# A change to a kernel

A Trainium2 kernel in raw Bass. Each change is traced through the code before it is run; then its result is given, and at the end why.

## The inputs

From the reference program:

~~~python
kernel_name = 'mk_lm_tower_d1_tok_ids1024_r4_81226e'
~~~

The reference program's inputs, by name, type and shape:

~~~text
x: int32 [32, 512]
L0_tok_weight: float32 [50257, 256]
L0_tok_keep_mask: float32 [50257, 1]
L0_attn_in_proj_w: float32 [768, 256]
L0_attn_conv_w: float32 [512, 1, 4]
L0_attn_conv_b: float32 [512]
L0_attn_x_proj_w: float32 [128, 512]
L0_attn_dt_proj_w: float32 [512, 512]
L0_attn_dt_proj_b: float32 [512]
L0_attn_A_log: float32 [512, 64]
L0_attn_D: float32 [512]
L0_attn_out_proj_w: float32 [256, 512]
L0_ffn_weight: float32 [256, 256]
L0_ffn_bias: float32 [256]
~~~

## The kernel

This version passes the check below. Parts that the changes do not touch are left out, as marked.

~~~python
from contextlib import ExitStack
import math
import concourse.bass as bass
from concourse import mybir
F32 = mybir.dt.float32
F32R = mybir.dt.float32r
F8 = mybir.dt.float8e4
I32 = mybir.dt.int32
ALU = mybir.AluOpType
ACT = mybir.ActivationFunctionType
AX = mybir.AxisListType
P = 128
LN_EPS = 1e-5
DECAY = 0.9
BLOCK = 32
FP6_MAX = 7.5
SCALE_FLOOR = 1e-30
OUT_SCALE = 0.25 * 0.1
TO_F8 = 2.0 ** -6
NUDGE = 2.0 ** -20
def lm_tower_kernel(nc, x, table, in_wT, conv_w, conv_b, dt_wT, dt_b, out_wT, ffn_w, ffn_b, turned, out):
    NSEQ, _, C = x.shape
    T = C * P
    D = table.shape[1] - 1
    DI = dt_wT.shape[0]
    TAPS = conv_w.shape[2]
    M = DI // P
    KD = D // P
    NB = D // BLOCK
    RING = 4
    assert T == 512 and KD == 2 and M == 4 and C == 4 and TAPS == 4 and NSEQ % RING == 0
    out_rows = out.rearrange("s (c p) d -> s p c d", p=P)
    with ExitStack() as ctx:
        def sb(name, shape, dt=F32):
            return ctx.enter_context(nc.sbuf_tensor(name, shape, dt))
        def psum(name, shape):
            return ctx.enter_context(nc.psum_tensor(name, shape, F32))
        def sem(name):
            return ctx.enter_context(nc.semaphore(name))
# ... lines 40 to 43 left out
        bias = sb("bias", [P, D])
# ... lines 45 to 48 left out
        ident = sb("ident", [P, P])
        decay = sb("decay", [P, T])
        neg_half = sb("neg_half", [P, C])
        ids = sb("ids", [P, 2, C], I32)
        rows = sb("rows", [P, RING, C, D + 1])
        h = rows[:, :, :, 0:D]
        n1 = sb("n1", [P, C, D])
# ... lines 56 to 68 left out
        turned_n = nc.dram_tensor("turned_n", (P, C * D), F32, kind="Internal").ap()
        xT_hi, xT_lo = sb("xT_hi", [P, KD, T], F32R), sb("xT_lo", [P, KD, T], F32R)
        stats1, stats2 = sb("stats1", [P, C, 6]), sb("stats2", [P, C, 6])
        mv1, mv2 = sb("mv1", [P, C, 2]), sb("mv2", [P, C, 2])
        ve1, ve2 = sb("ve1", [P, C]), sb("ve2", [P, C])
        nm1, nm2 = sb("nm1", [P, C]), sb("nm2", [P, C])
        rstd1, rstd2 = sb("rstd1", [P, C]), sb("rstd2", [P, C])
        nmr1, nmr2 = sb("nmr1", [P, C]), sb("nmr2", [P, C])
        amax, bscale, brecip = sb("amax", [P, C * NB]), sb("bscale", [P, C * NB]), sb("brecip", [P, C * NB])
        in_stage = g[:].rearrange("p m t -> p (m t)")[:, 0:KD * (DI + D)].rearrange("p (k o) -> p k o", k=KD)
# ... lines 79 to 87 left out
        Q = P // BLOCK
# ... lines 89 to 101 left out
        zeroed, ident_ready, const_ready = sem("zeroed"), sem("ident_ready"), sem("const_ready")
# ... lines 103 to 105 left out
        gate_b_ready = sem("gate_b_ready")
        ffn_step, ffn_t_psum, ffn_hi_ready, ffn_lo_ready = (
            sem(n) for n in ("ffn_step", "ffn_t_psum", "ffn_hi_ready", "ffn_lo_ready"))
        ids_loaded = [sem(f"ids_loaded{b}") for b in range(2)]
        gathered = [sem(f"gathered{b}") for b in range(RING)]
        stored = [sem(f"stored{b}") for b in range(2)]
        GATHERS = C * 16
        h_ready, bn1_done, aggr1_done, var1_ready, rstd1_ready, nmr1_ready, n1_ready, t1_psum = (
            sem(n) for n in ("h_ready", "bn1_done", "aggr1_done", "var1_ready", "rstd1_ready", "nmr1_ready",
                             "n1_ready", "t1_psum"))
        h_chunk, n1_chunk = sem("h_chunk"), sem("n1_chunk")
        nT_hi_ready, nT_lo_ready = sem("nT_hi_ready"), sem("nT_lo_ready")
        u_psum = [sem(f"u_psum{m}") for m in range(M)]
        tap3_done = [sem(f"tap3_done{m}") for m in range(M)]
        tap2_done = [sem(f"tap2_done{m}") for m in range(M)]
# ... lines 121 to 130 left out
        scan_ready = [sem(f"scan_ready{d}") for d in range(KD)]
        m_psum = [sem(f"m_psum{b}") for b in range(2)]
        h2_ready = [sem(f"h2_ready{b}") for b in range(2)]
        bn2_done, aggr2_done, var2_ready, rstd2_ready, nmr2_ready, n2_ready = (
            sem(n) for n in ("bn2_done", "aggr2_done", "var2_ready", "rstd2_ready", "nmr2_ready", "n2_ready"))
        amax_ready, bscale_ready, brecip_ready, q_ready, xd_ready, t2_psum = (
            sem(n) for n in ("amax_ready", "bscale_ready", "brecip_ready", "q_ready", "xd_ready", "t2_psum"))
        xb_ready = sem("xb_ready")
        turned_written, xT_loaded = sem("turned_written"), sem("xT_loaded")
        n_turned, n_written, nT_loaded = (sem(n) for n in ("n_turned", "n_written", "nT_loaded"))
        xT_hi_ready, xT_lo_ready = sem("xT_hi_ready"), sem("xT_lo_ready")
        bias_added, f_psum, result_ready = sem("bias_added"), sem("f_psum"), sem("result_ready")
        def f32(ap):
            return ap.bitcast(F32)
        def flat(ap):
            return ap.rearrange("p k t -> p (k t)")
        def by_token(xT_part):
            return flat(xT_part).rearrange("p (m a i) -> p m a i", a=Q, i=BLOCK)
        def later(v):
            return not isinstance(v, int) or v > 0
        class Step:
            def __init__(self, s, r, turn):
# ... lines 153 to 157 left out
                self.tail = not known or 0 <= s - 2 < NSEQ
                self.front = not known or s + 1 < NSEQ
                self.early = not known or s + 2 < NSEQ
                self.gather = not known or 0 <= s and s + 2 < NSEQ
                self.load = not known or 0 <= s and s + 3 < NSEQ
                self.first = known and s == 0
                self.second = known and s == 1
                self.by_block = not known or s - 1 < NSEQ - 2
                self.back_parts = (0, 1) if known and s - 1 == NSEQ - 1 else (None,)
                self.tail_parts = (0, 1) if known and s - 2 == NSEQ - 1 else (None,)
            def ring(self, k):
                return (self.r + k) % RING, self.turn + (self.r + k) // RING + 1
            def pair(self, k):
                return 2 * self.turn + (self.r + k) // 2 + 1
        def span(part):
            return slice(0, C) if part is None else slice(part * C // 2, (part + 1) * C // 2)
        def token_span(part):
            return slice(span(part).start * P, span(part).stop * P)
        def block_span(part):
            return slice(span(part).start * NB, span(part).stop * NB)
        def linear_psum(st):
            return psZ_chunks if st.back and not st.main else psO
        def turned_by_pe(s, part):
            return s - (NSEQ - 2) + 1 + (part or 0)
# ... lines 182 to 185 left out
        lead_in = Step(-1, -1 % RING, -1)
# ... lines 187 to 198 left out
        def _(sp):
            sp.dma_start(ids[:, 0, :], x[0]).then_inc(ids_loaded[0], 16)
            sp.dma_start(in_stage, in_wT.rearrange("(k p) o -> p k o", p=P)).then_inc(in_loaded, 16)
            sp.dma_start(ids[:, 1, :], x[1]).then_inc(ids_loaded[1], 16)
            sp.dma_start(fw, ffn_w.rearrange("(t p) k -> p t k", p=P)).then_inc(ffn_loaded, 16)
            sp.wait_ge(gathered[0], GATHERS)
            sp.dma_start(dt_stage[:], dt_wT.rearrange("(k p) o -> p k o", p=P)).then_inc(dt_loaded, 16)
            sp.dma_start(ow_stage[:], out_wT.rearrange("(k p) o -> p k o", p=P)).then_inc(ow_loaded, 16)
            sp.dma_start(cw[:], conv_w).then_inc(small_loaded, 16)
            sp.dma_start(cb[:], conv_b).then_inc(small_loaded, 16)
            sp.dma_start(dtb[:], dt_b).then_inc(small_loaded, 16)
            sp.dma_start(bias[:], ffn_b.partition_broadcast(P)).then_inc(bias_loaded, 16)
            sp.dma_start(ids[:, 0, :], x[2]).then_inc(ids_loaded[0], 16)
            def step(st):
                s = st.s
                if st.tail and st.main:
                    sp.wait_ge(xb_ready, s - 1)
                    sp.dma_start(turned, xb[:]).then_inc(turned_written, 16)
                    sp.wait_ge(turned_written, 16 * (s - 1))
                    for q in range(Q):
                        blocks = turned.rearrange("(a j) (q n) -> q j a n", a=Q, q=Q)[q]
                        sp.dma_start(xT[q * BLOCK:(q + 1) * BLOCK, :].rearrange("j (a n) -> j a n", a=Q),
                                     blocks).then_inc(xT_loaded, 16)
                if st.front:
                    sp.wait_ge(nT_lo_ready, s + 1)
                    sp.wait_ge(n_turned, s + 1)
                    sp.dma_start(turned_n, nb_blocks[:]).then_inc(n_written, 16)
                    sp.wait_ge(n_written, 16 * (s + 1))
                    for q in range(Q):
                        blocks = turned_n.rearrange("(a j) (q n) -> q j a n", a=Q, q=Q)[q]
                        sp.dma_start(nT[q * BLOCK:(q + 1) * BLOCK, :].rearrange("j (a n) -> j a n", a=Q),
                                     blocks).then_inc(nT_loaded, 16)
                if st.load:
                    ring, turn = st.ring(1)
                    sp.wait_ge(gathered[ring], GATHERS * turn)
                    sp.dma_start(ids[:, st.nb, :], x[s + 3]).then_inc(ids_loaded[st.nb], 16)
                if st.tail:
                    for part in st.tail_parts:
                        sp.wait_ge(result_ready, s - 1 + (part or 0))
                        sp.dma_start(out_rows[s - 2][:, span(part)],
                                     h2[:, st.b, span(part)]).then_inc(stored[st.b], 16)
            steps(sp, step)
            sp.wait_ge(stored[0], 16 * (NSEQ // 2))
            sp.wait_ge(stored[1], 16 * (NSEQ // 2 + 1))
        @block.gpsimd
        def _(pool):
            pool.memset(ident[:], 0.0).then_inc(zeroed, 1)
            pool.memset(decay[:], DECAY).then_inc(const_ready, 1)
            pool.memset(neg_half[:], -0.5).then_inc(const_ready, 1)
            pool.wait_ge(zeroed, 1)
            pool.affine_select(out=ident[:], in_=ident[:], compare_op=ALU.not_equal, fill=1.0, base=0,
                               pattern=[[-1, P]], channel_multiplier=1).then_inc(ident_ready, 1)
            def gather(b, ring, chunks):
                for c in chunks:
                    at = bass.IndirectOffsetOnAxis(ap=ids[:, b, c:c + 1], axis=0)
                    pool.indirect_dma_start(out=rows[:, ring, c, :], out_offset=None, in_=table,
                                            in_offset=at).then_inc(gathered[ring], 16)
            for n in range(2):
                pool.wait_ge(ids_loaded[n], 16)
                gather(n, n, range(C))
            pool.wait_ge(const_ready, 2)
            def step(st):
                s = st.s
                def split_g(m, s):
                    pool.wait_ge(g_hi_ready[m], s + 1)
                    if m == 0 and later(s):
                        pool.wait_ge(o_psum[1], s)
                    pool.tensor_tensor(g_lo[:, m, :], g[:, m, :], f32(g_hi[:, m, :]),
                                       ALU.subtract).then_inc(g_lo_ready[m], 1)
                def split_u(m):
                    pool.wait_ge(u_hi_ready[m], s + 1)
                    if m == 0 and later(s):
                        pool.wait_ge(z_psum[M - 1], s)
                    pool.tensor_tensor(u_lo[:, m, :], u[:, m, :], f32(u_hi[:, m, :]),
                                       ALU.subtract).then_inc(u_lo_ready[m], 1)
                def inverse_root1():
                    pool.wait_ge(var1_ready, s + 2)
                    if later(s + 1):
                        pool.wait_ge(n1_ready, s + 1)
                    pool.tensor_tensor(rstd1[:], ve1[:], neg_half[:], ALU.pow).then_inc(rstd1_ready, 1)
                    pool.wait_ge(rstd1_ready, s + 2)
                    pool.tensor_tensor(nmr1[:], nm1[:], rstd1[:], ALU.mult).then_inc(nmr1_ready, 1)
                def inverse_root2(part):
                    cs = span(part)
                    pool.wait_ge(var2_ready, s + (part or 0))
                    if later(s - 1):
                        pool.wait_ge(n2_ready, s - 1)
                    pool.tensor_tensor(rstd2[:, cs], ve2[:, cs], neg_half[:, cs],
                                       ALU.pow).then_inc(rstd2_ready, 1)
                    pool.wait_ge(rstd2_ready, s + (part or 0))
                    pool.tensor_tensor(nmr2[:, cs], nm2[:, cs], rstd2[:, cs], ALU.mult).then_inc(nmr2_ready, 1)
                def add_bias():
                    for part in st.tail_parts:
                        pool.wait_ge(n2_ready, s - 1 + (part or 0))
                        cs = h2[:, st.b, span(part)]
                        pool.tensor_tensor(cs, cs, bias[:].unsqueeze(1).to_broadcast([P, cs.shape[1], D]),
                                           ALU.add).then_inc(bias_added, 1)
                def split_xT():
                    pool.wait_ge(xT_hi_ready, s - 1)
                    pool.tensor_tensor(by_token(xT_lo[:]), xT_by_token, f32(by_token(xT_hi[:])),
                                       ALU.subtract).then_inc(xT_lo_ready, 1)
# ... lines 300 to 304 left out
                        for part in st.back_parts:
                            inverse_root2(part)
                    return
                if st.gather:
                    pool.wait_ge(ids_loaded[st.b], 16 * st.pair(2))
                    if later(s - 1):
                        pool.wait_ge(h2_ready[1], s - 1)
                if st.front:
                    inverse_root1()
                if st.back:
                    split_g(M - 1, s - 1)
                if st.gather:
                    gather(st.b, st.ring(2)[0], (0, 1))
                if st.main:
                    split_u(0)
                    split_u(1)
                if st.gather:
                    gather(st.b, st.ring(2)[0], (2, 3))
                if st.tail:
                    add_bias()
                if st.main:
                    split_u(2)
                    split_u(3)
                if st.tail:
                    split_xT()
                if st.back:
                    inverse_root2(None)
                if st.main:
                    split_g(0, s)
                    split_g(1, s)
                    split_g(2, s)
            step(lead_in)
            pool.wait_ge(dt_hi_ready, 1)
            pool.tensor_tensor(dt_lo[:], dt_stage[:], f32(dt_hi[:]), ALU.subtract).then_inc(dt_lo_ready, 1)
# ... lines 339 to 341 left out
        def _(act):
# ... lines 343 to 353 left out
            def step(st):
                s, nb = st.s, st.nb
                def first_tap(m):
                    act.wait_ge(u_psum[m], s + 1)
                    if later(s):
                        act.wait_ge(gated[m], s)
                    act.activation(u[:, m, :], u_psum_tile(st, m), ACT.Identity, bias=cb[:, m:m + 1],
                                   scale=cw[:, m, TAPS - 1:TAPS]).then_inc(tap3_done[m], 1)
                def split_u(m):
                    act.wait_ge(u_ready[m], s + 1)
                    if m == 0 and later(s):
                        act.wait_ge(z_psum[M - 1], s)
                    act.activation(u_hi[:, m, :], u[:, m, :], ACT.Copy).then_inc(u_hi_ready[m], 1)
                def tanh(m):
                    act.wait_ge(z_psum[m], s + 1)
                    act.activation(psZ[:, m % 2, :], psZ[:, m % 2, :], ACT.Tanh, bias=gate_b[:, m:m + 1],
                                   scale=0.5).then_inc(tanh_ready[m], 1)
                def split_g(m, s=s):
                    act.wait_ge(gated[m], s + 1)
                    if m == 0 and later(s):
                        act.wait_ge(o_psum[1], s)
                    act.activation(g_hi[:, m, :], g[:, m, :], ACT.Copy).then_inc(g_hi_ready[m], 1)
                def mask_rows(ahead):
                    ring, turn = st.ring(ahead)
                    act.wait_ge(gathered[ring], GATHERS * turn)
                    for c in range(C):
                        ins = act.activation(h[:, ring, c, :], h[:, ring, c, :], ACT.Copy,
                                             scale=rows[:, ring, c, D:D + 1])
                        if ahead == 1 and c < C - 1:
                            ins.then_inc(h_chunk, 1)
                    ins.then_inc(h_ready, 1)
                def normalise1():
                    ring = st.ring(1)[0]
                    act.wait_ge(nmr1_ready, s + 2)
                    if st.first:
                        act.wait_ge(t1_psum, 1)
                    elif st is not lead_in:
                        act.wait_ge(n_turned, s)
                    for c in range(C):
                        to, h_c = n1[:, c, :], h[:, ring, c, :]
                        if st is not lead_in:
                            to, h_c = n1_blocks[:, :, :, c, :], h_c.rearrange("p (k q j) -> p k q j", k=KD, q=Q)
                        ins = act.activation(to, h_c, ACT.Identity, bias=nmr1[:, c:c + 1],
                                             scale=rstd1[:, c:c + 1])
                        if st is lead_in and c < C - 1:
                            ins.then_inc(n1_chunk, 1)
                    ins.then_inc(n1_ready, 1)
                def normalise2(part):
                    act.wait_ge(nmr2_ready, s + (part or 0))
                    if later(s - 1):
                        act.wait_ge(q_ready, s - 1)
                    for c in range(C)[span(part)]:
                        if st.by_block:
                            to = n2_blocks[:, :, :, c, :]
                            h2_c = h2[:, nb, c, :].rearrange("p (k q j) -> p k q j", k=KD, q=Q)
                        else:
                            to, h2_c = n2[:, c, :], h2[:, nb, c, :]
                        ins = act.activation(to, h2_c, ACT.Identity, bias=nmr2[:, c:c + 1],
                                             scale=rstd2[:, c:c + 1])
                    ins.then_inc(n2_ready, 1)
                def split_xT():
                    if st.main:
                        act.wait_ge(xT_loaded, Q * 16 * (s - 1))
                        act.activation(by_token(xT_hi[:]), xT_by_token, ACT.Copy).then_inc(xT_hi_ready, 1)
                        return
                    for part in st.tail_parts:
                        act.wait_ge(t2_psum, turned_by_pe(s - 2, part))
                        t = token_span(part)
                        act.activation(xT_hi[:, :, t], xd_psum(part)[:, :, t], ACT.Copy).then_inc(xT_hi_ready, 1)
                def split_nT():
                    if st is lead_in:
                        act.wait_ge(t1_psum, 1)
                        act.activation(nT_hi[:, nb], psT[:], ACT.Copy).then_inc(nT_hi_ready, 1)
                        return
                    act.wait_ge(nT_loaded, Q * 16 * (s + 1))
                    if later(s):
                        act.wait_ge(m_psum[1], s)
                    act.activation(by_token(nT_hi[:, nb]), nT_by_token, ACT.Copy).then_inc(nT_hi_ready, 1)
                if st is lead_in:
                    mask_rows(1)
                    normalise1()
                    split_nT()
                    mask_rows(2)
                    return
                if not st.main:
                    if st.back:
# ... lines 440 to 451 left out
                if st.first:
                    first_tap(2)
                    first_tap(3)
                if st.front:
                    normalise1()
                split_u(0)
                split_u(1)
                if not st.first:
                    first_tap(2)
                    first_tap(3)
                split_u(2)
                if st.tail:
                    split_xT()
                split_u(3)
                if st.early:
                    mask_rows(2)
                if st.front:
                    split_nT()
                tanh(0)
                tanh(1)
                if st.back:
                    normalise2(None)
# ... lines 474 to 486 left out
        def _(dve):
            def blocks(ap):
                return ap.rearrange("p c (b k) -> p (c b) k", k=BLOCK)
            def spread(ap):
                return ap.unsqueeze(2).to_broadcast([P, ap.shape[1], BLOCK])
# ... lines 492 to 524 left out
            def choose_weight():
                dve.wait_ge(ffn_step, 11)
                dve.tensor_tensor(fd, fd, fabove, ALU.mult).then_inc(ffn_step, 1)
                dve.wait_ge(ffn_step, 12)
                dve.tensor_tensor(fq_low, fq_low, fd, ALU.add).then_inc(ffn_step, 1)
                dve.wait_ge(ffn_step, 13)
                dve.scalar_tensor_tensor(blocks(fw), blocks(fq_low), 1.0 / TO_F8, spread(bscale[:, 0:nw]),
                                         ALU.mult, ALU.mult).then_inc(ffn_step, 1)
# ... lines 533 to 535 left out
            def step(st):
                s, nb = st.s, st.nb
                taps_done = [0] * M
                def convolve(*order):
                    done = (tap3_done, tap2_done, tap1_done, u_ready)
                    for m in order:
                        taps_done[m] += 1
                        back = taps_done[m]
                        dve.wait_ge(done[back - 1][m], s + 1)
                        dve.scalar_tensor_tensor(u[:, m, back:T], u_psum_tile(st, m)[:, 0:T - back],
                                                 cw[:, m, TAPS - 1 - back:TAPS - back], u[:, m, back:T],
                                                 ALU.mult, ALU.add).then_inc(done[back][m], 1)
# ... lines 548 to 554 left out
                def statistics2(half):
                    dve.wait_ge(h2_ready[half], s)
                    for c in range(C)[span(half)]:
                        ins = dve.bn_stats(stats2[:, c, :], h2[:, nb, c, :])
                    if half == 1 or st.back_parts[0] is not None:
                        ins.then_inc(bn2_done, 1)
                def variance2(part):
                    dve.wait_ge(const_ready, 2)
                    dve.wait_ge(bn2_done, s + (part or 0))
                    for c in range(C)[span(part)]:
                        ins = dve.bn_aggr(mv2[:, c, :], stats2[:, c, :])
                    ins.then_inc(aggr2_done, 1)
                    dve.wait_ge(aggr2_done, s + (part or 0))
                    dve.tensor_scalar(nm2[:, span(part)], mv2[:, span(part), 0], -1.0, None, ALU.mult)
                    dve.tensor_scalar(ve2[:, span(part)], mv2[:, span(part), 1], LN_EPS, None,
                                      ALU.add).then_inc(var2_ready, 1)
                def block_max(part):
                    dve.wait_ge(n2_ready, s + (part or 0))
                    dve.tensor_reduce(amax[:, block_span(part)], blocks(n2[:, span(part)]), AX.X, ALU.max,
                                      apply_absolute_value=True).then_inc(amax_ready, 1)
                def block_scale(part):
                    bs = block_span(part)
                    dve.wait_ge(amax_ready, s + (part or 0))
                    dve.tensor_scalar(bscale[:, bs], amax[:, bs], 1.0 / FP6_MAX, SCALE_FLOOR, ALU.mult,
                                      ALU.max).then_inc(bscale_ready, 1)
                def inverse_scale(part):
                    bs = block_span(part)
                    if not st.main:
                        dve.wait_ge(t2_psum, turned_by_pe(s - 2, None))
                    dve.wait_ge(bscale_ready, s + (part or 0))
                    dve.reciprocal(brecip[:, bs], bscale[:, bs]).then_inc(brecip_ready, 1)
                def round_to_grid(part):
                    bs = block_span(part)
                    dve.wait_ge(const_ready, 2)
                    dve.wait_ge(brecip_ready, s + (part or 0))
                    dve.scalar_tensor_tensor(q8[:, bs], blocks(n2[:, span(part)]), TO_F8, spread(brecip[:, bs]),
                                             ALU.mult, ALU.mult, saturate=False).then_inc(q_ready, 1)
                def dequantise(part, own=True):
                    bs = block_span(part)
                    dve.wait_ge(const_ready, 2)
                    if own:
                        dve.wait_ge(q_ready, s + (part or 0))
                    dve.scalar_tensor_tensor(blocks(xd[:, span(part)]), q8[:, bs], 1.0 / TO_F8,
                                             spread(bscale[:, bs]), ALU.mult, ALU.mult).then_inc(xd_ready, 1)
                def split_xT(part, s=s):
                    t = token_span(part)
                    dve.wait_ge(xT_hi_ready, s - 1 + (part or 0))
                    dve.tensor_tensor(xT_lo[:, :, t], xd_psum(part)[:, :, t], f32(xT_hi[:, :, t]),
                                      ALU.subtract).then_inc(xT_lo_ready, 1)
                def add_linear(part):
                    cs = span(part)
                    dve.wait_ge(bias_added, s - 1 + (part or 0))
                    dve.wait_ge(f_psum, s - 1 + (part or 0))
                    dve.tensor_tensor(h2[:, st.b, cs], h2[:, st.b, cs], linear_psum(st)[:, cs, :],
                                      ALU.add).then_inc(result_ready, 1)
                def gate(m, s=s):
                    dve.wait_ge(tanh_ready[m], s + 1)
                    if later(s):
                        dve.wait_ge(g_lo_ready[m], s)
                    dve.scalar_tensor_tensor(g[:, m, :], psZ[:, m % 2, :], 3.0, u[:, m, :], ALU.add,
                                             ALU.mult).then_inc(gated[m], 1)
                def scan(d):
                    dve.wait_ge(o_psum[d], s)
                    if later(s - 1):
                        dve.wait_ge(m_psum[1], s - 1)
                    dve.tensor_tensor_scan(scanned[:, d, :], decay[:], psY[:, d, :], 0.0, ALU.mult,
                                           ALU.add).then_inc(scan_ready[d], 1)
# ... lines 622 to 647 left out
                        add_linear(0)
                        add_linear(1)
                    return
                def statistics1(ahead):
                    for c in range(C):
                        if ahead == 1 and c < C - 1:
                            dve.wait_ge(h_chunk, c + 1)
                        elif c in (0, C - 1):
                            dve.wait_ge(h_ready, s + ahead + 1)
                        ins = dve.bn_stats(stats1[:, c, :], h[:, st.ring(ahead)[0], c, :])
                    ins.then_inc(bn1_done, 1)
                def variance1(ahead):
                    dve.wait_ge(const_ready, 2)
                    dve.wait_ge(bn1_done, s + ahead + 1)
                    for c in range(C):
                        ins = dve.bn_aggr(mv1[:, c, :], stats1[:, c, :])
                    ins.then_inc(aggr1_done, 1)
                    dve.wait_ge(aggr1_done, s + ahead + 1)
                    if later(s + ahead):
                        dve.wait_ge(nmr1_ready, s + ahead)
                    dve.tensor_scalar(nm1[:], mv1[:, :, 0], -1.0, None, ALU.mult)
                    dve.tensor_scalar(ve1[:], mv1[:, :, 1], LN_EPS, None, ALU.add).then_inc(var1_ready, 1)
                def quantise():
                    block_scale(None)
                    inverse_scale(None)
                    round_to_grid(None)
                def turn_blocks():
                    dve.wait_ge(xd_ready, s - 1)
                    if later(s - 2):
                        dve.wait_ge(turned_written, 16 * (s - 2))
                    dve.transpose(xb[:], flat(xd[:])).then_inc(xb_ready, 1)
                def turn_n1():
                    dve.wait_ge(n1_ready, s + 2)
                    if later(s):
                        dve.wait_ge(n_written, 16 * s)
                    dve.transpose(nb_blocks[:], flat(n1[:])).then_inc(n_turned, 1)
                def split_nT():
                    dve.wait_ge(nT_hi_ready, s + 2)
                    if st is not lead_in:
                        dve.tensor_tensor(by_token(nT_lo[:, nb]), nT_by_token, f32(by_token(nT_hi[:, nb])),
                                          ALU.subtract).then_inc(nT_lo_ready, 1)
                        return
                    dve.tensor_tensor(nT_lo[:, nb], psT[:], f32(nT_hi[:, nb]), ALU.subtract).then_inc(nT_lo_ready, 1)
                if st is lead_in:
                    statistics1(1)
                    variance1(1)
                    weight_neighbours()
                    split_nT()
                    statistics1(2)
                    variance1(2)
                    return
                if st.tail:
                    dequantise(None, own=False)
                    turn_blocks()
                if st.back:
                    gate(M - 1, s - 1)
                convolve(0, 1, 0, 1, 0, 1)
                if st.front:
                    turn_n1()
                if st.back:
                    scan(0)
                    scan(1)
# ... lines 710 to 716 left out
                    statistics2(1)
                    variance2(None)
                if st.early:
                    statistics1(2)
                    variance1(2)
                gate(0)
                gate(1)
                if st.first:
                    choose_weight()
                if st.tail:
                    add_linear(None)
                if st.front:
                    split_nT()
                if st.back:
                    block_max(None)
                    quantise()
# ... lines 733 to 912 left out
def kernel(**inputs):
# ... lines 914 to 917 left out
    ids = np.asarray(inputs["x"])
# ... lines 919 to 935 left out
    for name, a in laid.items():
        a = np.ascontiguousarray(a)
        arrays[name] = a
        args.append(nc.dram_tensor(name, a.shape, mybir.dt.from_np(a.dtype), kind="ExternalInput").ap())
    d_model = laid["ffn_w"].shape[0]
    args.append(nc.dram_tensor("turned", (P, 4 * d_model), F32, kind="Internal").ap())
    args.append(nc.dram_tensor("out", (n_seq, n_tok, d_model), F32, kind="ExternalOutput").ap())
# ... lines 943 to 946 left out
~~~

## The check

Each version is built for the chip and then run in the instruction-level simulator with its race detector on. The run must end, and the outputs must be finite and agree with the reference within bounds. A version can fail by a data race, a semaphore race, a deadlock, NaN or inf, wrong values, a read of memory that it has not written, or a refusal by the build. The simulator fills memory that was never written with NaN and refuses most reads of bytes that still belong to an earlier tile.

## Change 1, to the kernel above

~~~diff
--- before.py
+++ after.py
@@ -15,6 +15,7 @@
 BLOCK = 32
 FP6_MAX = 7.5
 SCALE_FLOOR = 1e-30
+ROOT_SCALE = 1.0 / 16.0
 OUT_SCALE = 0.25 * 0.1
 TO_F8 = 2.0 ** -6
 NUDGE = 2.0 ** -20
@@ -28,7 +29,7 @@
     KD = D // P
     NB = D // BLOCK
     RING = 4
-    assert T == 512 and KD == 2 and M == 4 and C == 4 and TAPS == 4 and NSEQ % RING == 0
+    assert D * ROOT_SCALE ** 2 == 1.0 and T == 512 and KD == 2 and M == 4 and C == 4 and TAPS == 4 and NSEQ % RING == 0
     out_rows = out.rearrange("s (c p) d -> s p c d", p=P)
     with ExitStack() as ctx:
         def sb(name, shape, dt=F32):
@@ -49,7 +50,7 @@
         ident = sb("ident", [P, P])
         decay = sb("decay", [P, T])
         neg_half = sb("neg_half", [P, C])
-        ids = sb("ids", [P, 2, C], I32)
+        ids = sb("ids", [P, RING, C], I32)
         rows = sb("rows", [P, RING, C, D + 1])
         h = rows[:, :, :, 0:D]
         n1 = sb("n1", [P, C, D])
@@ -72,6 +73,9 @@
         mv1, mv2 = sb("mv1", [P, C, 2]), sb("mv2", [P, C, 2])
         ve1, ve2 = sb("ve1", [P, C]), sb("ve2", [P, C])
         nm1, nm2 = sb("nm1", [P, C]), sb("nm2", [P, C])
+        sum1, square1 = sb("sum1", [P, C]), sb("square1", [P, C])
+        minus_1, minus_mean, eps = sb("minus_1", [P, C]), sb("minus_mean", [P, C]), sb("eps", [P, C])
+        minus_mean_part, nm1_part = sb("minus_mean_part", [P, C]), sb("nm1_part", [P, C])
         rstd1, rstd2 = sb("rstd1", [P, C]), sb("rstd2", [P, C])
         nmr1, nmr2 = sb("nmr1", [P, C]), sb("nmr2", [P, C])
         amax, bscale, brecip = sb("amax", [P, C * NB]), sb("bscale", [P, C * NB]), sb("brecip", [P, C * NB])
@@ -106,7 +110,7 @@
         gate_b_ready = sem("gate_b_ready")
         ffn_step, ffn_t_psum, ffn_hi_ready, ffn_lo_ready = (
             sem(n) for n in ("ffn_step", "ffn_t_psum", "ffn_hi_ready", "ffn_lo_ready"))
-        ids_loaded = [sem(f"ids_loaded{b}") for b in range(2)]
+        ids_loaded = [sem(f"ids_loaded{b}") for b in range(RING)]
         gathered = [sem(f"gathered{b}") for b in range(RING)]
         stored = [sem(f"stored{b}") for b in range(2)]
         GATHERS = C * 16
@@ -114,6 +118,7 @@
             sem(n) for n in ("h_ready", "bn1_done", "aggr1_done", "var1_ready", "rstd1_ready", "nmr1_ready",
                              "n1_ready", "t1_psum"))
         h_chunk, n1_chunk = sem("h_chunk"), sem("n1_chunk")
+        mean1_ready, square1_ready = sem("mean1_ready"), sem("square1_ready")
         nT_hi_ready, nT_lo_ready = sem("nT_hi_ready"), sem("nT_lo_ready")
         u_psum = [sem(f"u_psum{m}") for m in range(M)]
         tap3_done = [sem(f"tap3_done{m}") for m in range(M)]
@@ -131,8 +136,8 @@
         scan_ready = [sem(f"scan_ready{d}") for d in range(KD)]
         m_psum = [sem(f"m_psum{b}") for b in range(2)]
         h2_ready = [sem(f"h2_ready{b}") for b in range(2)]
-        bn2_done, aggr2_done, var2_ready, rstd2_ready, nmr2_ready, n2_ready = (
-            sem(n) for n in ("bn2_done", "aggr2_done", "var2_ready", "rstd2_ready", "nmr2_ready", "n2_ready"))
+        bn2_done, aggr2_done, mean2_ready, var2_ready, rstd2_ready, nmr2_ready, n2_ready = (
+            sem(n) for n in ("bn2_done", "aggr2_done", "mean2_ready", "var2_ready", "rstd2_ready", "nmr2_ready", "n2_ready"))
         amax_ready, bscale_ready, brecip_ready, q_ready, xd_ready, t2_psum = (
             sem(n) for n in ("amax_ready", "bscale_ready", "brecip_ready", "q_ready", "xd_ready", "t2_psum"))
         xb_ready = sem("xb_ready")
@@ -158,9 +163,10 @@
                 self.tail = not known or 0 <= s - 2 < NSEQ
                 self.front = not known or s + 1 < NSEQ
                 self.early = not known or s + 2 < NSEQ
-                self.gather = not known or 0 <= s and s + 2 < NSEQ
-                self.load = not known or 0 <= s and s + 3 < NSEQ
+                self.gather = not known or s + 3 < NSEQ
+                self.load = not known or 0 <= s and s + 4 < NSEQ
                 self.first = known and s == 0
+                self.turn_ahead = (1, 2) if self.first else (2,) if self.early else ()
                 self.second = known and s == 1
                 self.by_block = not known or s - 1 < NSEQ - 2
                 self.back_parts = (0, 1) if known and s - 1 == NSEQ - 1 else (None,)
@@ -200,6 +206,7 @@
             sp.dma_start(ids[:, 0, :], x[0]).then_inc(ids_loaded[0], 16)
             sp.dma_start(in_stage, in_wT.rearrange("(k p) o -> p k o", p=P)).then_inc(in_loaded, 16)
             sp.dma_start(ids[:, 1, :], x[1]).then_inc(ids_loaded[1], 16)
+            sp.dma_start(ids[:, 2, :], x[2]).then_inc(ids_loaded[2], 16)
             sp.dma_start(fw, ffn_w.rearrange("(t p) k -> p t k", p=P)).then_inc(ffn_loaded, 16)
             sp.wait_ge(gathered[0], GATHERS)
             sp.dma_start(dt_stage[:], dt_wT.rearrange("(k p) o -> p k o", p=P)).then_inc(dt_loaded, 16)
@@ -208,7 +215,7 @@
             sp.dma_start(cb[:], conv_b).then_inc(small_loaded, 16)
             sp.dma_start(dtb[:], dt_b).then_inc(small_loaded, 16)
             sp.dma_start(bias[:], ffn_b.partition_broadcast(P)).then_inc(bias_loaded, 16)
-            sp.dma_start(ids[:, 0, :], x[2]).then_inc(ids_loaded[0], 16)
+            sp.dma_start(ids[:, 3, :], x[3]).then_inc(ids_loaded[3], 16)
             def step(st):
                 s = st.s
                 if st.tail and st.main:
@@ -219,19 +226,19 @@
                         blocks = turned.rearrange("(a j) (q n) -> q j a n", a=Q, q=Q)[q]
                         sp.dma_start(xT[q * BLOCK:(q + 1) * BLOCK, :].rearrange("j (a n) -> j a n", a=Q),
                                      blocks).then_inc(xT_loaded, 16)
-                if st.front:
-                    sp.wait_ge(nT_lo_ready, s + 1)
-                    sp.wait_ge(n_turned, s + 1)
+                for ahead in st.turn_ahead:
+                    sp.wait_ge(n_turned, s + ahead)
                     sp.dma_start(turned_n, nb_blocks[:]).then_inc(n_written, 16)
-                    sp.wait_ge(n_written, 16 * (s + 1))
+                    sp.wait_ge(n_written, 16 * (s + ahead))
+                    sp.wait_ge(nT_lo_ready, s + ahead)
                     for q in range(Q):
                         blocks = turned_n.rearrange("(a j) (q n) -> q j a n", a=Q, q=Q)[q]
                         sp.dma_start(nT[q * BLOCK:(q + 1) * BLOCK, :].rearrange("j (a n) -> j a n", a=Q),
                                      blocks).then_inc(nT_loaded, 16)
                 if st.load:
-                    ring, turn = st.ring(1)
+                    ring, turn = st.ring(0)
                     sp.wait_ge(gathered[ring], GATHERS * turn)
-                    sp.dma_start(ids[:, st.nb, :], x[s + 3]).then_inc(ids_loaded[st.nb], 16)
+                    sp.dma_start(ids[:, ring, :], x[s + 4]).then_inc(ids_loaded[ring], 16)
                 if st.tail:
                     for part in st.tail_parts:
                         sp.wait_ge(result_ready, s - 1 + (part or 0))
@@ -245,6 +252,10 @@
             pool.memset(ident[:], 0.0).then_inc(zeroed, 1)
             pool.memset(decay[:], DECAY).then_inc(const_ready, 1)
             pool.memset(neg_half[:], -0.5).then_inc(const_ready, 1)
+            pool.memset(minus_1[:], -1.0).then_inc(const_ready, 1)
+            pool.memset(minus_mean[:], -1.0 / D).then_inc(const_ready, 1)
+            pool.memset(minus_mean_part[:], -ROOT_SCALE / D).then_inc(const_ready, 1)
+            pool.memset(eps[:], LN_EPS).then_inc(const_ready, 1)
             pool.wait_ge(zeroed, 1)
             pool.affine_select(out=ident[:], in_=ident[:], compare_op=ALU.not_equal, fill=1.0, base=0,
                                pattern=[[-1, P]], channel_multiplier=1).then_inc(ident_ready, 1)
@@ -256,7 +267,7 @@
             for n in range(2):
                 pool.wait_ge(ids_loaded[n], 16)
                 gather(n, n, range(C))
-            pool.wait_ge(const_ready, 2)
+            pool.wait_ge(const_ready, 6)
             def step(st):
                 s = st.s
                 def split_g(m, s):
@@ -271,21 +282,31 @@
                         pool.wait_ge(z_psum[M - 1], s)
                     pool.tensor_tensor(u_lo[:, m, :], u[:, m, :], f32(u_hi[:, m, :]),
                                        ALU.subtract).then_inc(u_lo_ready[m], 1)
-                def inverse_root1():
-                    pool.wait_ge(var1_ready, s + 2)
-                    if later(s + 1):
-                        pool.wait_ge(n1_ready, s + 1)
+                def inverse_root1(ahead):
+                    pool.wait_ge(var1_ready, s + ahead + 1)
                     pool.tensor_tensor(rstd1[:], ve1[:], neg_half[:], ALU.pow).then_inc(rstd1_ready, 1)
-                    pool.wait_ge(rstd1_ready, s + 2)
+                    pool.wait_ge(rstd1_ready, s + ahead + 1)
                     pool.tensor_tensor(nmr1[:], nm1[:], rstd1[:], ALU.mult).then_inc(nmr1_ready, 1)
+                def mean1(ahead):
+                    pool.wait_ge(h_ready, s + ahead + 1)
+                    pool.tensor_tensor(nm1[:], sum1[:], minus_mean[:], ALU.mult)
+                    pool.tensor_tensor(nm1_part[:], sum1[:], minus_mean_part[:],
+                                       ALU.mult).then_inc(mean1_ready, 1)
+                def variance1(ahead):
+                    pool.wait_ge(square1_ready, s + ahead)
+                    pool.tensor_tensor(ve1[:], square1[:], eps[:], ALU.add).then_inc(var1_ready, 1)
                 def inverse_root2(part):
-                    cs = span(part)
-                    pool.wait_ge(var2_ready, s + (part or 0))
+                    cs, count = span(part), s + (part or 0)
+                    pool.wait_ge(aggr2_done, count)
                     if later(s - 1):
                         pool.wait_ge(n2_ready, s - 1)
+                    pool.tensor_tensor(nm2[:, cs], mv2[:, cs, 0], minus_1[:, cs], ALU.mult).then_inc(mean2_ready, 1)
+                    pool.tensor_tensor(ve2[:, cs], mv2[:, cs, 1], eps[:, cs], ALU.add).then_inc(var2_ready, 1)
+                    pool.wait_ge(var2_ready, count)
                     pool.tensor_tensor(rstd2[:, cs], ve2[:, cs], neg_half[:, cs],
                                        ALU.pow).then_inc(rstd2_ready, 1)
-                    pool.wait_ge(rstd2_ready, s + (part or 0))
+                    pool.wait_ge(mean2_ready, count)
+                    pool.wait_ge(rstd2_ready, count)
                     pool.tensor_tensor(nmr2[:, cs], nm2[:, cs], rstd2[:, cs], ALU.mult).then_inc(nmr2_ready, 1)
                 def add_bias():
                     for part in st.tail_parts:
@@ -305,34 +326,43 @@
                         for part in st.back_parts:
                             inverse_root2(part)
                     return
-                if st.gather:
-                    pool.wait_ge(ids_loaded[st.b], 16 * st.pair(2))
-                    if later(s - 1):
-                        pool.wait_ge(h2_ready[1], s - 1)
-                if st.front:
-                    inverse_root1()
+                def gather_ahead():
+                    ring, turn = st.ring(3)
+                    gather(ring, ring, range(C))
+                if st is lead_in:
+                    inverse_root1(1)
+                    pool.wait_ge(ids_loaded[2], 16)
+                    gather_ahead()
+                    mean1(2)
+                    return
+                if st.tail:
+                    add_bias()
                 if st.back:
                     split_g(M - 1, s - 1)
-                if st.gather:
-                    gather(st.b, st.ring(2)[0], (0, 1))
-                if st.main:
-                    split_u(0)
-                    split_u(1)
-                if st.gather:
-                    gather(st.b, st.ring(2)[0], (2, 3))
-                if st.tail:
-                    add_bias()
-                if st.main:
-                    split_u(2)
-                    split_u(3)
+                if st.first:
+                    variance1(1)
+                    inverse_root1(1)
+                if st.early:
+                    mean1(2)
+                split_u(0)
+                split_u(1)
+                if st.early:
+                    variance1(2)
+                    inverse_root1(2)
+                split_u(2)
+                split_u(3)
                 if st.tail:
                     split_xT()
+                if st.gather:
+                    ring, turn = st.ring(3)
+                    pool.wait_ge(ids_loaded[ring], 16 * turn)
                 if st.back:
                     inverse_root2(None)
-                if st.main:
-                    split_g(0, s)
-                    split_g(1, s)
-                    split_g(2, s)
+                if st.gather:
+                    gather_ahead()
+                split_g(0, s)
+                split_g(1, s)
+                split_g(2, s)
             step(lead_in)
             pool.wait_ge(dt_hi_ready, 1)
             pool.tensor_tensor(dt_lo[:], dt_stage[:], f32(dt_hi[:]), ALU.subtract).then_inc(dt_lo_ready, 1)
@@ -378,17 +408,26 @@
                     act.wait_ge(gathered[ring], GATHERS * turn)
                     for c in range(C):
                         ins = act.activation(h[:, ring, c, :], h[:, ring, c, :], ACT.Copy,
-                                             scale=rows[:, ring, c, D:D + 1])
+                                             scale=rows[:, ring, c, D:D + 1], accum_out=sum1[:, c:c + 1])
                         if ahead == 1 and c < C - 1:
                             ins.then_inc(h_chunk, 1)
                     ins.then_inc(h_ready, 1)
-                def normalise1():
-                    ring = st.ring(1)[0]
-                    act.wait_ge(nmr1_ready, s + 2)
-                    if st.first:
+                def n1_free(ahead):
+                    if st.first and ahead == 1:
                         act.wait_ge(t1_psum, 1)
-                    elif st is not lead_in:
-                        act.wait_ge(n_turned, s)
+                    else:
+                        act.wait_ge(n_turned, s + ahead - 1)
+                def square1_rows(ahead):
+                    ring = st.ring(ahead)[0]
+                    act.wait_ge(mean1_ready, s + ahead)
+                    n1_free(ahead)
+                    for c in range(C):
+                        ins = act.activation(n1[:, c, :], h[:, ring, c, :], ACT.Square, bias=nm1_part[:, c:c + 1],
+                                             scale=ROOT_SCALE, accum_out=square1[:, c:c + 1])
+                    ins.then_inc(square1_ready, 1)
+                def normalise1(ahead):
+                    ring = st.ring(ahead)[0]
+                    act.wait_ge(nmr1_ready, s + ahead + 1)
                     for c in range(C):
                         to, h_c = n1[:, c, :], h[:, ring, c, :]
                         if st is not lead_in:
@@ -431,9 +470,9 @@
                     act.activation(by_token(nT_hi[:, nb]), nT_by_token, ACT.Copy).then_inc(nT_hi_ready, 1)
                 if st is lead_in:
                     mask_rows(1)
-                    normalise1()
+                    normalise1(1)
+                    mask_rows(2)
                     split_nT()
-                    mask_rows(2)
                     return
                 if not st.main:
                     if st.back:
@@ -452,22 +491,26 @@
                 if st.first:
                     first_tap(2)
                     first_tap(3)
-                if st.front:
-                    normalise1()
+                    square1_rows(1)
                 split_u(0)
                 split_u(1)
+                if st.first:
+                    normalise1(1)
+                if st.early:
+                    mask_rows(2)
+                    square1_rows(2)
                 if not st.first:
                     first_tap(2)
                     first_tap(3)
-                split_u(2)
                 if st.tail:
                     split_xT()
+                split_u(2)
                 split_u(3)
                 if st.early:
-                    mask_rows(2)
+                    normalise1(2)
+                tanh(0)
                 if st.front:
                     split_nT()
-                tanh(0)
                 tanh(1)
                 if st.back:
                     normalise2(None)
@@ -559,15 +602,11 @@
                     if half == 1 or st.back_parts[0] is not None:
                         ins.then_inc(bn2_done, 1)
                 def variance2(part):
-                    dve.wait_ge(const_ready, 2)
+                    dve.wait_ge(const_ready, 6)
                     dve.wait_ge(bn2_done, s + (part or 0))
                     for c in range(C)[span(part)]:
                         ins = dve.bn_aggr(mv2[:, c, :], stats2[:, c, :])
                     ins.then_inc(aggr2_done, 1)
-                    dve.wait_ge(aggr2_done, s + (part or 0))
-                    dve.tensor_scalar(nm2[:, span(part)], mv2[:, span(part), 0], -1.0, None, ALU.mult)
-                    dve.tensor_scalar(ve2[:, span(part)], mv2[:, span(part), 1], LN_EPS, None,
-                                      ALU.add).then_inc(var2_ready, 1)
                 def block_max(part):
                     dve.wait_ge(n2_ready, s + (part or 0))
                     dve.tensor_reduce(amax[:, block_span(part)], blocks(n2[:, span(part)]), AX.X, ALU.max,
@@ -585,13 +624,13 @@
                     dve.reciprocal(brecip[:, bs], bscale[:, bs]).then_inc(brecip_ready, 1)
                 def round_to_grid(part):
                     bs = block_span(part)
-                    dve.wait_ge(const_ready, 2)
+                    dve.wait_ge(const_ready, 6)
                     dve.wait_ge(brecip_ready, s + (part or 0))
                     dve.scalar_tensor_tensor(q8[:, bs], blocks(n2[:, span(part)]), TO_F8, spread(brecip[:, bs]),
                                              ALU.mult, ALU.mult, saturate=False).then_inc(q_ready, 1)
                 def dequantise(part, own=True):
                     bs = block_span(part)
-                    dve.wait_ge(const_ready, 2)
+                    dve.wait_ge(const_ready, 6)
                     if own:
                         dve.wait_ge(q_ready, s + (part or 0))
                     dve.scalar_tensor_tensor(blocks(xd[:, span(part)]), q8[:, bs], 1.0 / TO_F8,
@@ -648,23 +687,21 @@
                         add_linear(0)
                         add_linear(1)
                     return
-                def statistics1(ahead):
+                def statistics1():
                     for c in range(C):
-                        if ahead == 1 and c < C - 1:
+                        if c < C - 1:
                             dve.wait_ge(h_chunk, c + 1)
-                        elif c in (0, C - 1):
-                            dve.wait_ge(h_ready, s + ahead + 1)
-                        ins = dve.bn_stats(stats1[:, c, :], h[:, st.ring(ahead)[0], c, :])
+                        else:
+                            dve.wait_ge(h_ready, 1)
+                        ins = dve.bn_stats(stats1[:, c, :], h[:, st.ring(1)[0], c, :])
                     ins.then_inc(bn1_done, 1)
-                def variance1(ahead):
-                    dve.wait_ge(const_ready, 2)
-                    dve.wait_ge(bn1_done, s + ahead + 1)
+                def variance1():
+                    dve.wait_ge(const_ready, 6)
+                    dve.wait_ge(bn1_done, 1)
                     for c in range(C):
                         ins = dve.bn_aggr(mv1[:, c, :], stats1[:, c, :])
                     ins.then_inc(aggr1_done, 1)
-                    dve.wait_ge(aggr1_done, s + ahead + 1)
-                    if later(s + ahead):
-                        dve.wait_ge(nmr1_ready, s + ahead)
+                    dve.wait_ge(aggr1_done, 1)
                     dve.tensor_scalar(nm1[:], mv1[:, :, 0], -1.0, None, ALU.mult)
                     dve.tensor_scalar(ve1[:], mv1[:, :, 1], LN_EPS, None, ALU.add).then_inc(var1_ready, 1)
                 def quantise():
@@ -676,10 +713,10 @@
                     if later(s - 2):
                         dve.wait_ge(turned_written, 16 * (s - 2))
                     dve.transpose(xb[:], flat(xd[:])).then_inc(xb_ready, 1)
-                def turn_n1():
-                    dve.wait_ge(n1_ready, s + 2)
-                    if later(s):
-                        dve.wait_ge(n_written, 16 * s)
+                def turn_n1(ahead):
+                    dve.wait_ge(n1_ready, s + ahead + 1)
+                    if not (st.first and ahead == 1):
+                        dve.wait_ge(n_written, 16 * (s + ahead - 1))
                     dve.transpose(nb_blocks[:], flat(n1[:])).then_inc(n_turned, 1)
                 def split_nT():
                     dve.wait_ge(nT_hi_ready, s + 2)
@@ -689,12 +726,10 @@
                         return
                     dve.tensor_tensor(nT_lo[:, nb], psT[:], f32(nT_hi[:, nb]), ALU.subtract).then_inc(nT_lo_ready, 1)
                 if st is lead_in:
-                    statistics1(1)
-                    variance1(1)
+                    statistics1()
+                    variance1()
                     weight_neighbours()
                     split_nT()
-                    statistics1(2)
-                    variance1(2)
                     return
                 if st.tail:
                     dequantise(None, own=False)
@@ -702,8 +737,8 @@
                 if st.back:
                     gate(M - 1, s - 1)
                 convolve(0, 1, 0, 1, 0, 1)
-                if st.front:
-                    turn_n1()
+                if st.first:
+                    turn_n1(1)
                 if st.back:
                     scan(0)
                     scan(1)
@@ -717,16 +752,15 @@
                     statistics2(1)
                     variance2(None)
                 if st.early:
-                    statistics1(2)
-                    variance1(2)
+                    turn_n1(2)
                 gate(0)
+                if st.front:
+                    split_nT()
                 gate(1)
                 if st.first:
                     choose_weight()
                 if st.tail:
                     add_linear(None)
-                if st.front:
-                    split_nT()
                 if st.back:
                     block_max(None)
                     quantise()
~~~

### Trace

1. Hunks in order.
- ROOT_SCALE and an assert that D * ROOT_SCALE ** 2 == 1.0.
- `ids` grows from 2 to RING slots, `ids_loaded` likewise.
- New [P, C] tiles: sum1, square1, minus_1, minus_mean, eps, minus_mean_part, nm1_part.
- New semaphores mean1_ready, square1_ready, mean2_ready.
- Step: gather, load and turn_ahead.
- SP: ids loads, the turned_n/nT loop, reordered waits.
- Pool: four memsets, const_ready 6, mean1, variance1, a new inverse_root2, new order, gather three ahead.
- ACT: accum_out on mask_rows, square1_rows, normalise1(ahead), new order.
- DVE: variance2 loses its tail, statistics1/variance1 only in the lead-in, turn_n1(ahead), split_nT moved.

2. Constants. const_ready is raised by decay, neg_half, minus_1, minus_mean, minus_mean_part and eps: six, and the printed waits ask 6. D = 256 from KD == 2, and 256/256 = 1, so the assert holds. Square(h/16 - mean/16) summed gives sum((h-mean)^2)/256, the variance. The new tiles cost 16 bytes a partition each, so space needs no sum. The new Pool operands are all SBUF fp32, and every constant has a memset before its first read.

3. Do the statistic counts agree? h_ready: lead-in 1 and 2, step s gives s+3; mean1(2) asks s+3 (2 in the lead-in). mean1_ready: lead-in 1, step s gives s+2; square1_rows asks 1, then s+2. square1_ready: step 0 gives 1 and 2, step s gives s+2, as variance1 asks. var1_ready: DVE 1, Pool 2 and 3 in step 0; inverse_root1 asks 1, 2, 3. nmr1_ready follows, and normalise1 asks s+ahead+1. All agree.

4. Can the removed n1_ready wait let Pool overwrite rstd1 or nmr1 under normalise1? inverse_root1(2) follows variance1(2), which waits square1_ready s+2. ACT raises that after the earlier normalise1 in its strict FIFO. From step 0 on, sum1 is rewritten by mask_rows(2) only after the previous square1_rows waited mean1_ready, whose producer is the last reader of sum1. square1 is rewritten after mean1_ready, which Pool raises behind the previous variance1. nm1_part is rewritten after h_ready s+3, behind the ACT reads of it. These close.

5. n1. square1_rows(1) in step 0 waits t1_psum 1; square1_rows(2) waits n_turned s+1. turn_n1 gives 1 and 2 in step 0, and s+2 in step s, so the previous transpose is done. normalise1 follows on the same engine. Closed by `act.wait_ge(n_turned, s + ahead - 1)`.

6. Gather. Lead-in ring(3): r = 3, turn = -1, giving slot 2 and turn 1, sequence 2. Step 0: slot 3, turn 1. Step 1: slot 0, turn 2, ids value 32, with x[4] loaded by SP in step 0 after gathered[0] reaches 64. Does the gather at step s overwrite rows of sequence s-1 still being read? It follows inverse_root2, which waits aggr2_done s, itself behind `dve.wait_ge(h2_ready[half], s)`. The add_h bodies are left out, but h2_ready marks their results as before. Closed.

7. mv2 now has a Pool reader. The next bn_aggr comes on DVE after block_max of the previous step, which waited n2_ready, behind nmr2_ready, behind both Pool reads. Closed. Pool's own reads wait mean2_ready and var2_ready, with counts s + part.

8. Deadlock in step 0. Pool variance1(1) needs square1_rows(1), which needs mean1_ready 1 from the lead-in. ACT square1_rows(2) needs n_turned 1, raised by turn_n1(1) after convolve of 0 and 1 and normalise1(1). mean1(2) on Pool follows inverse_root1(1). SP's second trip needs n_turned 2, then nT_lo_ready 2 from split_nT of step 0, which needs only the first nT load. No cycle is seen in the printed lines. The PE stream is left out.

9. turned_n. The old order was nT_lo_ready s+1, n_turned s+1, then the write `sp.dma_start(turned_n, nb_blocks[:])`. nT_lo_ready stood behind split_nT of the previous set, hence behind nT_loaded, hence behind the previous reads of turned_n. The new order is n_turned, write, n_written, and only then nT_lo_ready. Is the write still behind those reads?

10. Step 0 by hand. Trip ahead = 1: n_turned 1, write, n_written 16, nT_lo_ready 1, four DMAs reading turned_n into nT. Trip ahead = 2: n_turned 2, then the write to the same turned_n. n_turned 2 comes from turn_n1(2), behind n1_ready 3 and n_written 16. n1_ready 3 is normalise1(2), which on ACT stands before split_nT, the only printed waiter on nT_loaded 64. On DVE too, turn_n1(2) stands before split_nT. So nothing there requires nT_loaded 64 before the second write.

11. Does a later trip differ? Step 1 waits n_turned 3, from DVE step 1 before its split_nT. DVE has passed split_nT of step 0, which covers nT_loaded 64, while 128 is what marks the second set of reads done. In step s, 64(s+1) is not covered by xb_ready or result_ready before the write: xb_ready s-1 reaches 64s only, and the result_ready waited at the end of step s-1 also covers 64s; turned_written, which SP waits for from step 2 on, is not traced here. n_written concerns the write of the earlier set, not its reads.

12. Does the queue order help? All five DMAs are issued on SP. The Trainium skill's DMA page says a DMA is split over up to 16 engines, that nothing orders DMAs across them, and that a dependent DMA needs the earlier one's completion semaphore. Within one engine's queue an earlier read is finished when a later descriptor completes, but the read takes 32-row blocks regrouped by q and the write takes nb_blocks, so nothing printed places the same bytes on the same engine. The ordering is missing. In time the reads probably finish first, so values would probably stay right; a detector that follows semaphores would still report the pair.

13. nT itself: its rewrite still follows nT_lo_ready s+2, so nT_loaded is unambiguous for split_nT. nb_blocks is guarded by n_written 16(s+ahead-1).

14. Weighing: the arithmetic, counts and other buffers close. The one open access is the write of turned_n against the previous set's nT loads, first met in step 0, trip ahead = 2, on every schedule. What could spare it is a detector that treats one queue's DMAs as ordered. The forecast is a data race in DRAM.

Verdict before the run: it fails with a data race (chance of passing: 36 in 100).

### Result

The version failed with a data race.

~~~text
RaceCondition: Single-core race (core 0)
WRITE(turned_n) without proper synchronization with prior op READ(turned_n) that updates nT_loaded to 16, but this WRITE only waited on nT_loaded >= 0. Both are SDMA packets (numbered per (queue, engine) ring, over the whole run, in the order their producers registered them): prior is packets on HWDGE queue of SP (qSPDynamicHW) engines 0,1,2,3,4,5,6,7,8,9,10,11,12,13,14,15 (#13 on engine 0); current is packets on HWDGE queue of SP (qSPDynamicHW) engines 0,1,2,3,4,5,6,7,8,9,10,11,12,13,14,15 (#17 on engine 0): the two DMAs spray these bytes over their engines differently (or the simulator does  [cut]
Prior Instruction I-69 :  SP DMACopy wait:S[nT_lo_ready]>=1 out=[dt.float32@nT_set:[[1024, 32], [256, 4], [1, 256]]] in=[dt.float32@turned_n_set:[[1024, 32], [32768, 4], [1, 256]]] queue=qSPDynamicHW mode=Copy oob_is_err=True cce_op=AluOpType.bypass single_packet=False ant_dge_precooked=True  update:S[nT_loaded]+=16
Current Instruction I-74 :  SP DMACopy wait:S[n_turned]>=2 out=[dt.float32@turned_n_set:[[1024, 128], [1, 1024]]] in=[dt.float32@nb_blocks_set:[[1024, 128], [1, 1024]]] queue=qSPDynamicHW mode=Copy oob_is_err=True cce_op=AluOpType.bypass single_packet=False ant_dge_precooked=True  update:S[n_written]+=16
~~~

## Trying a fix

Steps 9 to 12 found it: I-69 is an `nT` load reading `turned_n` in trip `ahead = 1`; I-74 is trip 2's write, holding only `n_turned` 2 and `nT_loaded` 0. A repair must wait for all four previous loads, 64 counts per trip, before that write.

~~~diff
--- before.py
+++ after.py
@@ -229,4 +229,6 @@
                 for ahead in st.turn_ahead:
                     sp.wait_ge(n_turned, s + ahead)
+                    if later(s + ahead - 1):
+                        sp.wait_ge(nT_loaded, Q * 16 * (s + ahead - 1))
                     sp.dma_start(turned_n, nb_blocks[:]).then_inc(n_written, 16)
                     sp.wait_ge(n_written, 16 * (s + ahead))
~~~

Trip k now waits for `nT_loaded` 64(k-1), the sum of every load issued before it, so all earlier reads of `turned_n` have ended; trip 1 needs none. SP issued those loads already, so no cycle arises, and later increments follow the wait. `nT_lo_ready` stays after the write, as the change intended. The remaining risk is a second fault in the left-out PE stream or the reordered engines, hidden by the early stop. Chance of passing: 85 in 100.

The patched version passed the check.

The pass confirms that waiting for the loads' full count cures the fault; the patched version was not run on a chip. It gives up only the overlap of the write with the previous set's `nT` loads, and keeps `nT_lo_ready` after the write. The same wait in `turn_n1`, before its transpose, would also order the write, but would hold DVE until those loads had landed; that form was not run. The risk named in the left-out PE stream did not show.

## Why change 1 failed

Before the change, `nT_lo_ready` stood before the write, and `n_turned` s+1 tied it too, since `normalise1` and `turn_n1` of step s followed `split_nT` of step s-1. The change moved `nT_lo_ready` behind the write, and turning n1 one step further ahead loosened the second tie. The Trainium skill's DMA page decides: across engines only a completion semaphore orders DMAs. On a chip the bytes are equally unprotected; whether a run goes wrong depends on timing, not run.

The trace in hindsight. The forecast was right, by the right cause. Steps 9, 10 and 12 decided it: the moved wait, the hand run of step 0 and the lack of order across engines. Step 11's 64(s+1) and 64s recount correctly, since `xb_ready` s-1 follows `q_ready` s-1, behind `normalise2` of step s-1, after that step's `split_nT`. The result settles step 14's doubt: sharing a queue did not spare the pair. Within one ring a later write does come after an earlier read, but the message, which is cut off before its alternative ends, reports that the two DMAs spread these bytes over their engines differently, so that order does not cover the pair. Step 6 leaned on left-out add_h and step 8 on the left-out PE stream; the patched version keeps both unchanged, and it passed.

To carry over. When a wait is moved past a DMA that rewrites a buffer which earlier DMAs read, or the producer of a remaining wait is moved earlier, follow the remaining waits back to the completion count of those reads, since sharing one queue does not order the write behind them where the DMAs put the same bytes on different engines.
